# A change to a kernel

A Trainium2 kernel in raw Bass. Each change is traced through the code before it is run; then its result is given, and at the end why.

## The inputs

From the reference program:

~~~python
kernel_name = 'mk_sandwich_d1_jaxref_r2_2c6d74'
_drawn_inputs = setup_inputs
def setup_inputs(seed: int=0):
    np.random.seed(seed)
    _w = jnp.asarray
    def _L0_attn_setup():
        import jax, jax.numpy as jnp
        import numpy as np
        NUM_HEADS = 16
        key = jax.random.key(seed)
        ks = jax.random.split(key, 9)
        B, S, D = (2, 1024, 1024)
        scale = 1.0 / np.sqrt(D).astype(np.float32)
        x = jax.random.normal(ks[0], (B, S, D), jnp.float32)
        wq = jax.random.normal(ks[1], (D, D), jnp.float32) * scale
        wk = jax.random.normal(ks[2], (D, D), jnp.float32) * scale
        wv = jax.random.normal(ks[3], (D, D), jnp.float32) * scale
        wo = jax.random.normal(ks[4], (D, D), jnp.float32) * scale
        bq = jax.random.normal(ks[5], (D,), jnp.float32) * 0.02
        bk = jax.random.normal(ks[6], (D,), jnp.float32) * 0.02
        bv = jax.random.normal(ks[7], (D,), jnp.float32) * 0.02
        bo = jax.random.normal(ks[8], (D,), jnp.float32) * 0.02
        return {'x': x, 'wq': wq, 'bq': bq, 'wk': wk, 'bk': bk, 'wv': wv, 'bv': bv, 'wo': wo, 'bo': bo}
    _L0_attn_in = _L0_attn_setup()
    def _L0_ffn_setup():
        import jax, jax.numpy as jnp
        import numpy as np
        B, T, D = (4, 512, 1024)
        N, S, H = (8, 8, 8)
        ETA = 1.0
        key = jax.random.key(seed)
        ks = jax.random.split(key, 9)
        return {'x': jax.random.normal(ks[0], (B, T, D), jnp.float32), 'select_weight': jax.random.normal(ks[1], (N, D, S), jnp.float32) / D, 'select_mean_diff': jax.random.normal(ks[2], (N, D), jnp.float32) / D, 'imp_center': jax.random.normal(ks[3], (N,), jnp.float32), 'imp_slope': jax.random.normal(ks[4], (N,), jnp.float32) * 5.0, 'lora_update': jax.random.normal(ks[5], (N, D, H), jnp.float32) * 0.02, 'lora_degen': jax.random.normal(ks[6], (N, D, H), jnp.float32) * 0.02, 'bias_w': jax.random.normal(ks[7], (N, D), jnp.float32) * 0.02, 'debias_w': jax.random.normal(ks[8], (N, D), jnp.float32) * 0.02}
    _L0_ffn_in = _L0_ffn_setup()
    _d = {'L0_attn_x': _L0_attn_in['x'], 'L0_attn_wq': _L0_attn_in['wq'], 'L0_attn_bq': _L0_attn_in['bq'], 'L0_attn_wk': _L0_attn_in['wk'], 'L0_attn_bk': _L0_attn_in['bk'], 'L0_attn_wv': _L0_attn_in['wv'], 'L0_attn_bv': _L0_attn_in['bv'], 'L0_attn_wo': _L0_attn_in['wo'], 'L0_attn_bo': _L0_attn_in['bo'], 'L0_ffn_select_weight': _L0_ffn_in['select_weight'], 'L0_ffn_select_mean_diff': _L0_ffn_in['select_mean_diff'], 'L0_ffn_imp_center': _L0_ffn_in['imp_center'], 'L0_ffn_imp_slope': _L0_ffn_in['imp_slope'], 'L0_ffn_lora_update': _L0_ffn_in['lora_update'], 'L0_ffn_lora_degen': _L0_ffn_in['lora_degen'], 'L0_ffn_bias_w': _L0_ffn_in['bias_w'], 'L0_ffn_debias_w': _L0_ffn_in['debias_w']}
    _x0 = _d['L0_attn_x']
    _d['L0_attn_x'] = jax.random.normal(jax.random.fold_in(jax.random.key(seed), 1), (2, 2048, 1024), dtype=_x0.dtype)
    del _x0
    return _d
def setup_inputs(seed=0):
    import zlib
    import numpy as np
    out = dict(_drawn_inputs(seed))
    spreads = {}
    factors = {'L0_attn_bq': 4.513, 'L0_attn_bk': 8.0, 'L0_ffn_debias_w': 5.239}
    for name, (base, spread) in spreads.items():
        noise = np.random.default_rng([zlib.crc32(name.encode()), seed]).standard_normal(out[name].shape)
        drawn = base * np.exp(spread * noise) if base else spread * noise
        out[name] = jnp.asarray(drawn.astype(out[name].dtype))
    for name, factor in factors.items():
        out[name] = (out[name] * factor).astype(out[name].dtype)
    return out
~~~

## The kernel

This version passes the check below. Parts that the changes do not touch are left out, as marked.

~~~python
# ... lines 1 to 3 stand in the diff
ALU = mybir.AluOpType
ACT = mybir.ActivationFunctionType
F32 = mybir.dt.float32
F16 = mybir.dt.float16
BF16 = mybir.dt.bfloat16
AX_X = mybir.AxisListType.X
P = 128
B, S, D, H = 2, 2048, 1024, 16
HD = D // H
BH = B * H
KT = D // P
EPS = 1e-5
TOK = 512
SUB = TOK // P
NC = S // TOK
QT = S // P
# ... lines 20 to 26 stand in the diff
def project_phase(nc, x, w_qkv, b_cols, b_v, ident_in, q_scratch, k_scratch, v_scratch):
    with ExitStack() as ctx:
        sb = lambda name, shape, dt: ctx.enter_context(nc.sbuf_tensor(name, shape, dt))
        psum = lambda name, shape: ctx.enter_context(nc.psum_tensor(name, shape, F32))
        sem = lambda name: ctx.enter_context(nc.semaphore(name))
        NT = B * NC
        N_QK = 2 * D // P
        N_V = SUB * D // 512
        WRING = 3
        ident = sb("ident_a", [P, P], F32)
        bias_cols = sb("bias_cols", [P, N_QK], F32)
        bias_scaled = sb("bias_scaled", [P, N_QK], F32)
        bv_row = sb("bv_row", [P, D], F32)
        w_raw = sb("w_raw", [P, WRING, D], F32)
        w_hi = sb("w_hi", [P, 3, KT, D], F16)
        w_lo = sb("w_lo", [P, 3, KT, D], F16)
# ... lines 43 to 50 left out
        xt_hi = sb("xt_hi", [P, 2, KT, TOK], F16)
        xt_lo = sb("xt_lo", [P, 2, KT, TOK], F16)
        qk_full = sb("qk_full", [P, 4, TOK], F32)
        qk_split = sb("qk_split", [P, 4, 2, TOK], F16)
        v_full = sb("v_full", [P, 2, 512], F32)
        v_split = sb("v_split", [P, 2, H, 2, HD], F16)
        tr_ps = [psum(f"tr_ps{i}", [P, TOK]) for i in range(2)]
        qk_ps = [psum(f"qk_ps{i}", [P, TOK]) for i in range(4)]
        v_ps = [psum(f"v_ps{i}", [P, 512]) for i in range(2)]
        consts_loaded = sem("consts_loaded_a")
        set_done = sem("set_done_a")
# ... lines 62 to 95 left out
        block = ctx.enter_context(nc.Block())
        @block.sync
        def _(sp):
            sp.dma_start(x_in[:], x_view[0, 0]).then_inc(x_loaded, 16)
            sp.dma_start(ident[:], ident_in).then_inc(consts_loaded, 16)
# ... lines 101 to 132 left out
        def _(pool):
            nc.gpsimd.memset(eps[:], EPS).then_inc(set_done, 1)
            nc.gpsimd.memset(minus_half[:], -0.5).then_inc(set_done, 1)
            pool.wait_ge(set_done, 2)
# ... lines 137 to 140 left out
            def norm_scale(n):
                pool.wait_ge(moments_done, n + 1)
                nc.gpsimd.tensor_tensor(var_eps[:], moments[:, :, 1], eps[:], ALU.add).then_inc(var_done, 1)
# ... lines 144 to 152 left out
        def _(dve):
            dve.wait_ge(consts_loaded, 48)
            nc.vector.tensor_scalar(bias_scaled[:], bias_cols[:], QKV_SCALE, None, ALU.mult).then_inc(consts_scaled, 1)
            nc.vector.tensor_scalar(bv_row[:], bv_row[:], QKV_SCALE, None, ALU.mult).then_inc(consts_scaled, 1)
            def norm_stats(n):
                dve.wait_ge(x_loaded, 16 * n + 16)
                for s in range(SUB):
                    for h in range(2):
                        last = nc.vector.bn_stats(stats[:, s, h, :], x_in[:, s, h * 512:(h + 1) * 512])
                last.then_inc(stats_done, 1)
                dve.wait_ge(stats_done, 1)
                dve.sem_clear(stats_done)
                for s in range(SUB):
                    last = nc.vector.bn_aggr(moments[:, s, :], stats[:, s].rearrange("p h e -> p (h e)"))
                last.then_inc(moments_done, 1)
            def norm_apply(n):
# ... lines 169 to 171 left out
                for s in range(SUB):
                    nc.vector.tensor_scalar(x_norm[:, s, :], x_in[:, s, :], moments[:, s, 0:1], rstd[:, s:s + 1],
                                            ALU.subtract, ALU.mult).then_inc(x_norm_done, 1)
            def xt_low(n, b, k):
                dve.wait_ge(xt_hi_done, KT * n + k + 1)
                nc.vector.scalar_tensor_tensor(xt_lo[:, b, k, :], tr_ps[k % 2][:], X_SCALE, xt_hi[:, b, k, :],
                                               ALU.mult, ALU.subtract).then_inc(xt_lo_done, 1)
            def split_weight(m, k):
                n = m * KT + k
                dve.wait_ge(w_hi_done, n + 1)
                nc.vector.scalar_tensor_tensor(w_lo[:, m, k, :], w_raw[:, n % WRING, :], W_SCALE, w_hi[:, m, k, :],
                                               ALU.mult, ALU.subtract).then_inc(w_lo_done, 1)
            def step(n, c, b, first, last):
# ... lines 185 to 191 left out
                for j in range(N_QK):
# ... lines 193 to 195 left out
                    nc.vector.tensor_tensor(qk_split[:, j % 4, 1, :], qk_full[:, j % 4, :], qk_split[:, j % 4, 0, :],
                                            ALU.subtract).then_inc(qk_lo_done, 1)
# ... lines 198 to 204 left out
                def v_low(j):
# ... lines 206 to 208 left out
                    nc.vector.tensor_tensor(v_split[:, s % 2, heads, 1, :],
                                            v_full[:, j % 2, :].rearrange("p (h f) -> p h f", f=HD),
                                            v_split[:, s % 2, heads, 0, :], ALU.subtract).then_inc(v_lo_done, 1)
                for j in range(N_V):
# ... lines 213 to 216 left out
                    nc.vector.scalar_tensor_tensor(v_full[:, j % 2, :], v_ps[j % 2][:], PROJ_UNSCALE,
                                                   bv_row[:, half * 512:(half + 1) * 512],
                                                   ALU.mult, ALU.add).then_inc(v_full_done, 1)
# ... lines 220 to 225 left out
        def _(act):
            act.wait_ge(consts_scaled, 2)
            def xt_high(n, b, k):
                act.wait_ge(tr_done, KT * n + k + 1)
                nc.scalar.activation(xt_hi[:, b, k, :], tr_ps[k % 2][:], ACT.Copy, scale=X_SCALE).then_inc(
                    xt_hi_done, 1)
            def split_weight(m, k):
                n = m * KT + k
                act.wait_ge(w_loaded[n % WRING], 16 * (n // WRING + 1))
                nc.scalar.activation(w_hi[:, m, k, :], w_raw[:, n % WRING, :], ACT.Copy, scale=W_SCALE).then_inc(
                    w_hi_done, 1)
            def step(n, c, b, first, last):
# ... lines 238 to 242 left out
                for j in range(N_QK):
# ... lines 244 to 249 left out
                    nc.scalar.activation(qk_full[:, j % 4, :], qk_ps[j % 4][:], ACT.Identity,
                                         bias=bias_scaled[:, j:j + 1], scale=PROJ_UNSCALE).then_inc(qk_full_done, 1)
                    nc.scalar.activation(qk_split[:, j % 4, 0, :], qk_ps[j % 4][:], ACT.Identity,
                                         bias=bias_scaled[:, j:j + 1], scale=PROJ_UNSCALE).then_inc(qk_hi_done, 1)
                    if not last and j >= KT:
                        xt_high(n + 1, 1 - b, j - KT)
                for j in range(N_V):
# ... lines 257 to 261 left out
                    nc.scalar.activation(v_split[:, s % 2, heads, 0, :],
                                         v_full[:, j % 2, :].rearrange("p (h f) -> p h f", f=HD),
                                         ACT.Copy).then_inc(v_hi_done, 1)
            tiles(act, step)
        @block.tensor
        def _(pe):
            def transposes(n, k):
                if not isinstance(n, int) or n > 0 or k >= 2:
                    pe.wait_ge(xt_lo_done, KT * n + k - 1)
                for s in range(SUB):
                    last = nc.tensor.transpose(tr_ps[k % 2][:, s * P:(s + 1) * P], x_norm[:, s, k * P:(k + 1) * P],
                                               ident[:])
                last.then_inc(tr_done, 1)
            def step(n, c, b, first, last):
                if first:
# ... lines 277 to 281 left out
                for j in range(N_QK):
                    m, cols = j // KT, slice((j % KT) * P, (j % KT + 1) * P)
                    if first and j % KT == 0:
                        pe.wait_ge(w_lo_done, KT * (m + 1))
                    if not first or j >= 4:
                        pe.wait_ge(qk_hi_done, N_QK * n + j - 3)
                    for k in range(KT):
                        nc.tensor.matmul(qk_ps[j % 4][:], w_lo[:, m, k, cols], xt_hi[:, b, k, :], start=(k == 0),
                                         stop=False)
                        nc.tensor.matmul(qk_ps[j % 4][:], w_hi[:, m, k, cols], xt_lo[:, b, k, :], start=False,
                                         stop=False)
                        mm = nc.tensor.matmul(qk_ps[j % 4][:], w_hi[:, m, k, cols], xt_hi[:, b, k, :], start=False,
                                              stop=(k == KT - 1))
                    mm.then_inc(qk_ps_done, 1)
                    if not last and j >= KT:
                        if j == KT:
                            pe.wait_ge(x_norm_done, SUB * n + 2 * SUB)
                        transposes(n + 1, j - KT)
                if first:
                    pe.wait_ge(w_lo_done, 3 * KT)
                for j in range(N_V):
                    toks, cols = slice(j // 2 * P, (j // 2 + 1) * P), slice(j % 2 * 512, (j % 2 + 1) * 512)
                    if not first or j >= 2:
                        pe.wait_ge(v_full_done, N_V * n + j - 1)
                    for k in range(KT):
                        nc.tensor.matmul(v_ps[j % 2][:], xt_lo[:, b, k, toks], w_hi[:, 2, k, cols], start=(k == 0),
                                         stop=False)
                        nc.tensor.matmul(v_ps[j % 2][:], xt_hi[:, b, k, toks], w_lo[:, 2, k, cols], start=False,
                                         stop=False)
                        mm = nc.tensor.matmul(v_ps[j % 2][:], xt_hi[:, b, k, toks], w_hi[:, 2, k, cols], start=False,
# ... lines 312 to 397 stand in the diff
            sp.dma_start(ident[:], ident_in).then_inc(consts_loaded, 16)
# ... lines 399 to 653 stand in the diff
        sb = lambda name, shape, dt: ctx.enter_context(nc.sbuf_tensor(name, shape, dt))
        psum = lambda name, shape: ctx.enter_context(nc.psum_tensor(name, shape, F32))
        sem = lambda name: ctx.enter_context(nc.semaphore(name))
        NT = B * QT
        HALF = 512
        halves = [slice(0, HALF), slice(HALF, D)]
        SEL, LOW, DIF = slice(0, 64), slice(64, 128), slice(128, 136)
        ident = sb("ident_c", [P, P], F32)
        w_raw = sb("wo_raw", [P, 2, D], F32)
        w_hi = sb("wo_hi", [P, KT, D], F16)
        w_lo = sb("wo_lo", [P, KT, D], F16)
        bo_row = sb("bo_row", [P, D], F32)
        ffn_w = sb("ffn_w", [P, KT, FF], F32)
# ... lines 667 to 679 left out
        ot_hi = [sb(f"ot_hi{i}", [P, KT, P], F16) for i in range(2)]
        ot_lo = [sb(f"ot_lo{i}", [P, KT, P], F16) for i in range(2)]
# ... lines 682 to 710 left out
        set_done = sem("set_done_c")
# ... lines 712 to 763 left out
        block = ctx.enter_context(nc.Block())
        @block.sync
        def _(sp):
            def load(m, t, r):
                sp.dma_start(o_in[r][:].rearrange("p (h f) -> p h f", f=HD), o_view[r % 2, t]).then_inc(
                    tile_loaded[r], 16)
                sp.dma_start(x_in[r][:], x_view[r % 2, t]).then_inc(tile_loaded[r], 16)
            sp.dma_start(ident[:], ident_in).then_inc(consts_loaded, 16)
# ... lines 772 to 799 left out
        def _(pe):
            def transpose_attention(m, r):
                for h in range(2):
# ... lines 803 to 805 left out
                    for k in range(4):
                        at = slice((4 * h + k) * P, (4 * h + k + 1) * P)
                        tr = nc.tensor.transpose(ot_ps[h][:, k * P:(k + 1) * P], o_in[r][:, at], ident[:])
                    tr.then_inc(ot_ps_done, 1)
            def project(m, r, h):
# ... lines 811 to 814 left out
                for k in range(KT):
# ... lines 816 to 819 left out
                    mm = nc.tensor.matmul(proj_ps[h][:], ot_hi[r % 2][:, k, :], w_hi[:, k, halves[h]], start=False,
                                          stop=(k == KT - 1))
                mm.then_inc(proj_done, 1)
            def transpose_x2(m, r):
                pe.wait_ge(x2_done, m + 1)
                for h in range(2):
                    if h == 0 and (not isinstance(m, int) or m > 1):
                        pe.wait_ge(mixed_done, 2 * m - 2)
                    for k in range(4):
                        at = slice((4 * h + k) * P, (4 * h + k + 1) * P)
                        tr = nc.tensor.transpose(ffn_ps[h][:, k * P:(k + 1) * P], x2[r][:, at], ident[:])
                    tr.then_inc(x2t_ps_done, 1)
            def ffn_dots(m):
# ... lines 833 to 835 left out
                for k in range(KT):
                    mm = nc.tensor.matmul(dots_ps[:], x2t[:, k, :], ffn_w[:, k, :], start=(k == 0),
# ... lines 838 to 1094 left out
    q_scratch = nc.dram_tensor("q_scratch", (NC, BH, HD, 2, TOK), F16, kind="Internal").ap()
    k_scratch = nc.dram_tensor("k_scratch", (NC, BH, HD, 2, TOK), F16, kind="Internal").ap()
    v_scratch = nc.dram_tensor("v_scratch", (BH, P, QT, 2 * HD), F16, kind="Internal").ap()
# ... lines 1098 to 1101 left out
def kernel(L0_attn_x, L0_attn_wq, L0_attn_bq, L0_attn_wk, L0_attn_bk, L0_attn_wv, L0_attn_bv, L0_attn_wo, L0_attn_bo,
# ... lines 1103 to 1132 left out
    for name, array in arrays.items():
        array = np.ascontiguousarray(array)
        given[f"in_{name}"] = array
        aps.append(nc.dram_tensor(f"in_{name}", array.shape, mybir.dt.from_np(array.dtype), kind="ExternalInput").ap())
    aps.append(nc.dram_tensor("out", (B * S, D), F32, kind="ExternalOutput").ap())
# ... lines 1138 to 1140 left out
~~~

## The check

Each version is built for the chip and then run in the instruction-level simulator with its race detector on. The run must end, and the outputs must be finite and agree with the reference within bounds. A version can fail by a data race, a semaphore race, a deadlock, NaN or inf, wrong values, a read of memory that it has not written, or a refusal by the build. The simulator fills memory that was never written with NaN and refuses most reads of bytes that still belong to an earlier tile.

## Change 1, to the kernel above

~~~diff
--- before.py
+++ after.py
@@ -1,3 +1,4 @@
+import math
 from contextlib import ExitStack
 import concourse.bass as bass
 from concourse import mybir
@@ -20,7 +21,9 @@
 N_EXP, N_SEL, N_LOW = 8, 8, 8
 FF = N_EXP * N_SEL + N_EXP * N_LOW + N_EXP
 MIX = N_EXP * N_LOW + N_EXP
-X_SCALE, W_SCALE, QKV_SCALE, P_SCALE = 2.0 ** 4, 2.0 ** 8, 2.0 ** 3, 2.0 ** 15
+X_SCALE, W_SCALE, QKV_SCALE, P_SCALE = 2.0 ** 4, 2.0 ** 8, 2.0 ** 3, 2.0 ** 8
+LOG_P_SCALE = math.log(P_SCALE)
+MAX_SCALE = 2.0 ** 5
 PROJ_UNSCALE = QKV_SCALE / (X_SCALE * W_SCALE)
 SOFTMAX_SCALE = HD ** -0.5 / QKV_SCALE ** 2
 OUT_UNSCALE = 1.0 / (QKV_SCALE * W_SCALE)
@@ -312,86 +315,88 @@
                                               stop=(k == KT - 1))
                     mm.then_inc(v_ps_done, 1)
             tiles(pe, step)
-UNIT_KEYS = 8
-UNITS = []
-for t in range(QT):
-    cut = t + 1 if t < UNIT_KEYS else (t + 2) // 2
-    UNITS += [(t, k, n) for k, n in ((0, cut), (cut, t + 1 - cut)) if n]
-NU = len(UNITS)
-N_ONE = UNIT_KEYS
-N_TWO = QT - UNIT_KEYS
-GROUPS = []
-for u, (_, _, n) in enumerate(UNITS):
-    cut = n if n <= 4 else (n + 1) // 2
-    GROUPS += [(u, j, m) for j, m in ((0, cut), (cut, n - cut)) if m]
-NG = len(GROUPS)
-PT_SLOT = [2 * (u % 2) + (j > 0) for u, j, _ in GROUPS]
-UNIT_GROUPS = [[g for g in range(NG) if GROUPS[g][0] == u] for u in range(NU)]
+GQ = 4
+N_GROUPS = QT // GQ
+BANK = 512
+BANKS = []
+for g in range(N_GROUPS):
+    for kb in range(GQ * g + 1):
+        BANKS.append([(g, kb, GQ * g, 0)])
+    BANKS.append([(g, GQ * g + 1, GQ * g + 1, 0), (g, GQ * g + 3, GQ * g + 3, 3 * P)])
+    BANKS.append([(g, GQ * g + 2, GQ * g + 2, (1 - len(BANKS) % 2) * 2 * P)])
+NB = len(BANKS)
+NU = NB // 2
+FIRST_BANK = [min(b for b in range(NB) if BANKS[b][0][0] == g) for g in range(N_GROUPS)]
+LAST_BANK = [max(b for b in range(NB) if BANKS[b][0][0] == g) for g in range(N_GROUPS)]
+UNIT_COLS = [(BANKS[2 * u][0][3] if len(BANKS[2 * u]) == 1 else 0,
+              BANK + sum((GQ * g + GQ - t) * P for g, _, t, _ in BANKS[2 * u + 1])) for u in range(NU)]
+CHUNKS = [(t, k, min(GQ, t + 1 - k)) for t in range(QT) for k in range(0, t + 1, GQ)]
+N_CHUNKS = len(CHUNKS)
+CHUNK_SUM = [sum(c[2] for c in CHUNKS[:i + 1]) for i in range(N_CHUNKS)]
+CHUNK_UNIT = [(s - 1) * NU // CHUNK_SUM[-1] for s in CHUNK_SUM]
+LAST_CHUNK = [max(i for i in range(N_CHUNKS) if CHUNKS[i][0] // GQ == g) for g in range(N_GROUPS)]
+ROW_UNIT = [CHUNK_UNIT[i] + 1 for i in LAST_CHUNK]
+assert ROW_UNIT[-1] == NU and max(ROW_UNIT[:-1]) < NU
 HEAD_LOADS = 7
-MERGE = {"top": 2, "shrink": 4, "invert": 7, "scale": 9, "add": 16}
+SLOTS = 3
 def attend_phase(nc, q_scratch, k_scratch, v_scratch, o_scratch, ident_in, mask_in):
     with ExitStack() as ctx:
         sb = lambda name, shape, dt: ctx.enter_context(nc.sbuf_tensor(name, shape, dt))
         psum = lambda name, shape: ctx.enter_context(nc.psum_tensor(name, shape, F32))
         sem = lambda name: ctx.enter_context(nc.semaphore(name))
+        slots = range(SLOTS)
         ident = sb("ident_b", [P, P], F32)
-        ident16 = sb("ident16", [P, P], BF16)
+        ident_bf = sb("ident_bf", [P, P], BF16)
+        ident_f16 = sb("ident_f16", [P, P], F16)
         mask = sb("mask", [P, P], BF16)
-        q_hi2 = [sb(f"q_hi2_{i}", [P, S], F16) for i in range(2)]
-        q_lo2 = [sb(f"q_lo2_{i}", [P, S], F16) for i in range(2)]
-        k_both = [sb(f"k_both_{i}", [P, S], F16) for i in range(2)]
-        v_both = [sb(f"v_both_{i}", [P, QT, 2, HD], F16) for i in range(2)]
-        probs = [sb(f"probs{i}", [P, UNIT_KEYS * P], F32) for i in range(3)]
-        pt_hi = sb("pt_hi", [P, 4, 4 * P], F16)
-        pt_lo = sb("pt_lo", [P, 4, 4 * P], F16)
-        row_max = [sb(f"row_max{i}", [P, NU], F32) for i in range(2)]
-        neg_max = [sb(f"neg_max{i}", [P, NU], F32) for i in range(2)]
-        row_sum = [sb(f"row_sum{i}", [P, NU], F32) for i in range(2)]
-        o_unit = [sb(f"o_unit{i}", [P, NU, HD], F32) for i in range(2)]
-        o_head = [sb(f"o_head{i}", [P, QT, HD], F32) for i in range(2)]
-        neg_scale = sb("neg_scale", [P, 1], F32)
-        neg_top = sb("neg_top", [P, N_TWO], F32)
-        gap = sb("gap", [P, N_TWO, 2], F32)
-        shrink = sb("shrink", [P, N_TWO, 2], F32)
-        sum_part = sb("sum_part", [P, N_TWO, 2], F32)
-        sum_all = sb("sum_all", [P, QT], F32)
-        inv_sum = sb("inv_sum", [P, QT], F32)
-        weight = sb("weight", [P, NU], F32)
-        s_ps = [psum(f"s_ps{i}", [P, UNIT_KEYS * P]) for i in range(2)]
-        t_ps = [psum(f"t_ps{i}", [P, 4 * P]) for i in range(3)]
-        o_ps = psum("o_ps", [P, HD])
+        exp_bias = sb("exp_bias", [P, 1], F32)
+        q_hi2 = [sb(f"q_hi2_{i}", [P, S], F16) for i in slots]
+        k_both = [sb(f"k_both_{i}", [P, S], F16) for i in slots]
+        q_lo_max = [sb(f"q_lo_max_{i}", [P, S], F16) for i in slots]
+        k_hi_one = [sb(f"k_hi_one_{i}", [P, S], F16) for i in slots]
+        v_one = [sb(f"v_one_{i}", [P, QT, 2, HD + 1], F16) for i in slots]
+        probs = [sb(f"probs{i}", [P, 2 * BANK], F32) for i in range(3)]
+        p_hi = [sb(f"p_hi{i}", [P, 2 * BANK], F16) for i in range(3)]
+        p_lo = [sb(f"p_lo{i}", [P, 2 * BANK], F16) for i in range(3)]
+        chunk_max = sb("chunk_max", [P, N_GROUPS, GQ, N_GROUPS], F32)
+        group_max = sb("group_max", [P, N_GROUPS, GQ], F32)
+        max_cols = sb("max_cols", [P, GQ, HD + 1], F16)
+        inv_sum = sb("inv_sum", [P, GQ], F32)
+        o_head = [sb(f"o_head{i}", [P, QT, HD], F32) for i in slots]
+        st_ps = [psum(f"st_ps{i}", [P, 2 * BANK]) for i in range(2)]
+        max_ps = [psum(f"max_ps{i}", [P, BANK]) for i in range(2)]
+        row_ps = psum("row_ps", [P, BANK])
+        o_ps = psum("o_ps", [P, GQ, P])
         consts_loaded = sem("consts_loaded_b")
-        head_loaded = [sem(f"head_loaded{i}") for i in range(2)]
-        ident16_done = sem("ident16_done")
+        head_loaded = [sem(f"head_loaded{i}") for i in slots]
+        zero_done = sem("zero_done")
         set_done = sem("set_done_b")
-        s_done = sem("s_done")
-        max_done = sem("max_done")
-        neg_done = sem("neg_done")
+        chunk_ps_done = sem("chunk_ps_done")
+        chunk_done = sem("chunk_done")
+        group_max_done = sem("group_max_done")
+        max_cols_done = sem("max_cols_done")
+        row_ps_done = sem("row_ps_done")
+        row_done = sem("row_done")
+        st_done = sem("st_done")
         exp_done = sem("exp_done")
-        t_done = sem("t_done")
-        pt_hi_done = sem("pt_hi_done")
-        pt_lo_done = sem("pt_lo_done")
+        hi0_done = sem("hi0_done")
+        lo0_done = sem("lo0_done")
+        hi1_done = sem("hi1_done")
+        lo1_done = sem("lo1_done")
         pv_done = sem("pv_done")
-        o_unit_done = sem("o_unit_done")
-        top_done = sem("top_done")
-        gap_done = sem("gap_done")
-        shrink_done = sem("shrink_done")
-        part_done = sem("part_done")
-        sum_done = sem("sum_done")
         inv_done = sem("inv_done")
-        weight_done = sem("weight_done")
-        scaled_done = sem("scaled_done")
-        merged_done = sem("merged_done")
-        o_stored = [sem(f"o_stored{i}") for i in range(2)]
+        o_done = sem("o_done")
+        o_stored = [sem(f"o_stored{i}") for i in slots]
         def heads(eng, head):
             head(0, 0, 0, True, False)
-            with eng.Fori(0, BH // 2 - 1) as i:
-                head(2 * i + 1, 1, i, False, False)
-                head(2 * i + 2, 0, i + 1, False, False)
-            head(BH - 1, 1, BH // 2 - 1, False, True)
-        def t_bank(g):
-            u, j, _ = GROUPS[g]
-            return t_ps[2] if j else t_ps[u % 2]
+            with eng.Fori(0, (BH - 2) // SLOTS) as i:
+                head(3 * i + 1, 1, i, False, False)
+                head(3 * i + 2, 2, i, False, False)
+                head(3 * i + 3, 0, i + 1, False, False)
+            head(BH - 1, 1, BH // SLOTS, False, True)
+        def chunks(u):
+            return [i for i in range(N_CHUNKS) if CHUNK_UNIT[i] == u]
+        SETS = 4 * SLOTS + 4
         block = ctx.enter_context(nc.Block())
         @block.sync
         def _(sp):
@@ -399,255 +404,231 @@
             sp.dma_start(mask[:], mask_in).then_inc(consts_loaded, 16)
             def load(n, slot):
                 halves = (slice(0, HD), slice(HD, P))
-                for part, tile in ((0, q_hi2), (1, q_lo2)):
-                    for rows in halves:
-                        sp.dma_start(tile[slot][rows, :].rearrange("f (c n) -> f c n", c=NC),
-                                     q_scratch[:, n, :, part, :].rearrange("c f n -> f c n")).then_inc(
-                            head_loaded[slot], 16)
+                by_feature = lambda tile, rows: tile[slot][rows, :].rearrange("f (c n) -> f c n", c=NC)
+                q_part = lambda part: q_scratch[:, n, :, part, :].rearrange("c f n -> f c n")
+                k_part = lambda part: k_scratch[:, n, :, part, :].rearrange("c f n -> f c n")
                 for part, rows in enumerate(halves):
-                    sp.dma_start(k_both[slot][rows, :].rearrange("f (c n) -> f c n", c=NC),
-                                 k_scratch[:, n, :, part, :].rearrange("c f n -> f c n")).then_inc(
-                        head_loaded[slot], 16)
-                sp.dma_start(v_both[slot][:].rearrange("p t l f -> p (t l f)"),
-                             v_scratch[n].rearrange("p t e -> p (t e)")).then_inc(head_loaded[slot], 16)
+                    sp.dma_start(by_feature(q_hi2, rows), q_part(0)).then_inc(head_loaded[slot], 16)
+                    sp.dma_start(by_feature(k_both, rows), k_part(part)).then_inc(head_loaded[slot], 16)
+                sp.dma_start(by_feature(q_lo_max, halves[0]), q_part(1)).then_inc(head_loaded[slot], 16)
+                sp.dma_start(by_feature(k_hi_one, halves[0]), k_part(0)).then_inc(head_loaded[slot], 16)
+                sp.dma_start(v_one[slot][:, :, :, 0:HD], v_scratch[n].rearrange("p t (l f) -> p t l f", l=2)).then_inc(
+                    head_loaded[slot], 16)
             def store(n, slot):
-                sp.wait_ge(merged_done, 2 * n + 2)
+                sp.wait_ge(o_done, N_GROUPS * n + N_GROUPS)
                 sp.dma_start(o_scratch[n], o_head[slot][:].rearrange("p t f -> p (t f)")).then_inc(o_stored[slot], 16)
-            load(0, 0)
-            load(1, 1)
-            with sp.Fori(0, BH // 2 - 1) as i:
-                for slot in range(2):
-                    n = 2 * i + 2 + slot
-                    sp.wait_ge(pv_done, NU * n - NU)
-                    load(n, slot)
-                    store(n - 2, slot)
-            store(BH - 2, 0)
-            store(BH - 1, 1)
-            for slot in range(2):
-                sp.wait_ge(o_stored[slot], 16 * (BH // 2 + 1))
+            for n in range(SLOTS):
+                load(n, n)
+            store(0, 0)
+            load(SLOTS, 0)
+            with sp.Fori(0, (BH - 2) // SLOTS - 1) as i:
+                for r in range(SLOTS):
+                    store(3 * i + 1 + r, (1 + r) % SLOTS)
+                    load(3 * i + 1 + r + SLOTS, (1 + r) % SLOTS)
+            for n in range(BH - 4, BH):
+                store(n, n % SLOTS)
+                if n + SLOTS < BH:
+                    load(n + SLOTS, n % SLOTS)
+            for slot in slots:
+                sp.wait_ge(o_stored[slot], 16 * (len(range(slot, BH, SLOTS)) + 1))
         @block.tensor
         def _(pe):
-            def scores(u, n, slot, use):
-                t, k0, blocks = UNITS[u]
-                if u == 0:
+            def chunk_scores(i, n, slot, use):
+                t, k0, blocks = CHUNKS[i]
+                if i == 0:
                     pe.wait_ge(head_loaded[slot], 16 * HEAD_LOADS * use + 16 * HEAD_LOADS)
-                for j in range(0, blocks, 4):
-                    w = min(4, blocks - j) * P
-                    keys = slice((k0 + j) * P, (k0 + j) * P + w)
-                    dst = s_ps[u % 2][:, j * P:j * P + w]
-                    diagonal = k0 + j + w // P == t + 1
-                    nc.tensor.matmul(dst, q_lo2[slot][:, t * P:(t + 1) * P], k_both[slot][:, keys], start=True,
-                                     stop=False)
-                    mm = nc.tensor.matmul(dst, q_hi2[slot][:, t * P:(t + 1) * P], k_both[slot][:, keys], start=False,
-                                          stop=not diagonal)
-                    if diagonal:
-                        mm = nc.tensor.matmul(dst[:, w - P:w], ident16[:], mask[:], start=False, stop=True)
-                mm.then_inc(s_done, 1)
-            def transposes(g, n):
-                u, j, blocks = GROUPS[g]
-                if j == 0:
-                    pe.wait_ge(exp_done, NU * n + u + 1)
-                before = [x for x in range(NG) if t_bank(x) is t_bank(g)]
-                back = max([x for x in before if x < g], default=before[-1] - NG)
-                if not isinstance(n, int) or NG * n + back >= 0:
-                    pe.wait_ge(pt_lo_done, NG * n + back + 1)
-                for i in range(blocks):
-                    tr = nc.tensor.transpose(t_bank(g)[:, i * P:(i + 1) * P],
-                                             probs[u % 3][:, (j + i) * P:(j + i + 1) * P], ident[:])
-                tr.then_inc(t_done, 1)
-            def times_v(u, n, slot):
-                t, k0, blocks = UNITS[u]
-                if not isinstance(n, int) or NU * n + u > 0:
-                    pe.wait_ge(o_unit_done, NU * n + u)
-                for g in UNIT_GROUPS[u]:
-                    _, j, count = GROUPS[g]
-                    pe.wait_ge(pt_lo_done, NG * n + g + 1)
-                    for i in range(count):
-                        at = slice(i * P, (i + 1) * P)
-                        kb = k0 + j + i
-                        nc.tensor.matmul(o_ps[:], pt_lo[:, PT_SLOT[g], at], v_both[slot][:, kb, 0, :], start=(j + i == 0),
-                                         stop=False)
-                        nc.tensor.matmul(o_ps[:], pt_hi[:, PT_SLOT[g], at], v_both[slot][:, kb, 1, :], start=False,
-                                         stop=False)
-                        mm = nc.tensor.matmul(o_ps[:], pt_hi[:, PT_SLOT[g], at], v_both[slot][:, kb, 0, :], start=False,
-                                              stop=(j + i == blocks - 1))
+                if not isinstance(n, int) or N_CHUNKS * n + i >= 2:
+                    pe.wait_ge(chunk_done, N_CHUNKS * n + i - 1)
+                w = blocks * P
+                diagonal = k0 + blocks == t + 1
+                mm = nc.tensor.matmul(max_ps[i % 2][:, 0:w], q_hi2[slot][:, t * P:(t + 1) * P],
+                                      k_both[slot][:, k0 * P:k0 * P + w], start=True, stop=not diagonal)
+                if diagonal:
+                    mm = nc.tensor.matmul(max_ps[i % 2][:, w - P:w], ident_bf[:], mask[:], start=False, stop=True)
+                mm.then_inc(chunk_ps_done, 1)
+            def max_row(g, n):
+                pe.wait_ge(max_cols_done, N_GROUPS * n + g + 1)
+                if not isinstance(n, int) or N_GROUPS * n + g > 0:
+                    pe.wait_ge(row_done, N_GROUPS * n + g)
+                for b in range(GQ):
+                    mm = nc.tensor.matmul(row_ps[0:HD + 1, b * P:(b + 1) * P], max_cols[:, b, :], ident_f16[:],
+                                          start=True, stop=True)
+                mm.then_inc(row_ps_done, 1)
+            def scores(u, n, slot):
+                if not isinstance(n, int) or NU * n + u >= 2:
+                    pe.wait_ge(exp_done, NU * n + u - 1)
+                for b in (2 * u, 2 * u + 1):
+                    if b in FIRST_BANK:
+                        pe.wait_ge(row_done, N_GROUPS * n + BANKS[b][0][0] + 1)
+                    for g, kb, t, at in BANKS[b]:
+                        w = (GQ * g + GQ - t) * P
+                        at += b % 2 * BANK
+                        keys, queries = slice(kb * P, (kb + 1) * P), slice(t * P, t * P + w)
+                        dst = st_ps[u % 2][:, at:at + w]
+                        nc.tensor.matmul(dst, k_hi_one[slot][:, keys], q_lo_max[slot][:, queries], start=True, stop=False)
+                        mm = nc.tensor.matmul(dst, k_both[slot][:, keys], q_hi2[slot][:, queries], start=False,
+                                              stop=(kb != t))
+                        if kb == t:
+                            mm = nc.tensor.matmul(dst[:, 0:P], mask[:], ident_bf[:], start=False, stop=True)
+                mm.then_inc(st_done, 1)
+            def times_v(b, n, slot):
+                u = b // 2
+                pe.wait_ge((lo0_done, lo1_done)[b % 2], NU * n + u + 1)
+                first = b in FIRST_BANK
+                if first and (not isinstance(n, int) or N_GROUPS * n + BANKS[b][0][0] > 0):
+                    pe.wait_ge(o_done, N_GROUPS * n + BANKS[b][0][0])
+                for g, kb, t0, at in BANKS[b]:
+                    at += b % 2 * BANK
+                    for t in range(t0, GQ * g + GQ):
+                        rows = slice(at + (t - t0) * P, at + (t - t0 + 1) * P)
+                        dst = o_ps[:, t % GQ, 0:HD + 1]
+                        nc.tensor.matmul(dst, p_lo[u % 3][:, rows], v_one[slot][:, kb, 0, :], start=first, stop=False)
+                        first = False
+                        nc.tensor.matmul(dst, p_hi[u % 3][:, rows], v_one[slot][:, kb, 1, :], start=False, stop=False)
+                        mm = nc.tensor.matmul(dst, p_hi[u % 3][:, rows], v_one[slot][:, kb, 0, :], start=False,
+                                              stop=(b == LAST_BANK[g] or kb == t))
                 mm.then_inc(pv_done, 1)
             def head(n, slot, use, first, last):
-                if first:
-                    scores(0, n, slot, use)
-                    scores(1, n, slot, use)
+                after, before = (slot + 1) % SLOTS, (slot + 2) % SLOTS
                 for u in range(NU):
-                    transposes(UNIT_GROUPS[u][0], n)
-                    if u + 2 < NU:
-                        scores(u + 2, n, slot, use)
-                    elif not last:
-                        scores(u + 2 - NU, n + 1, 1 - slot, use + slot)
-                    for g in UNIT_GROUPS[u][1:]:
-                        transposes(g, n)
-                    if u >= 1:
-                        times_v(u - 1, n, slot)
+                    scores(u, n, slot)
+                    if u >= 2:
+                        times_v(2 * u - 4, n, slot)
                     elif not first:
-                        times_v(NU - 1, n - 1, 1 - slot)
+                        times_v(2 * u - 4 + NB, n - 1, before)
+                    if u == 0:
+                        max_row(N_GROUPS - 1, n)
+                    if not last:
+                        for g in range(N_GROUPS):
+                            if ROW_UNIT[g] == u:
+                                max_row(g, n + 1)
+                        for i in chunks(u):
+                            chunk_scores(i, n + 1, after, use + (slot == SLOTS - 1))
+                    if u >= 2:
+                        times_v(2 * u - 3, n, slot)
+                    elif not first:
+                        times_v(2 * u - 3 + NB, n - 1, before)
                 if last:
-                    times_v(NU - 1, n, slot)
+                    for b in range(NB - 4, NB):
+                        times_v(b, n, slot)
             pe.wait_ge(consts_loaded, 32)
-            pe.wait_ge(ident16_done, 1)
+            pe.wait_ge(set_done, SETS)
+            for i in range(N_CHUNKS):
+                chunk_scores(i, 0, 0, 0)
+                for g in range(N_GROUPS - 1):
+                    if i == LAST_CHUNK[g] + 1:
+                        max_row(g, 0)
             heads(pe, head)
         @block.vector
         def _(dve):
+            for i in slots:
+                nc.vector.memset(q_lo_max[i][HD:P, :], 0.0).then_inc(set_done, 1)
+                nc.vector.memset(k_hi_one[i][HD:P, :], 0.0).then_inc(zero_done, 1)
+                nc.vector.memset(v_one[i][:, :, 0, HD:HD + 1], 1.0).then_inc(set_done, 1)
+                nc.vector.memset(v_one[i][:, :, 1, HD:HD + 1], 0.0).then_inc(set_done, 1)
+            dve.wait_ge(zero_done, SLOTS)
+            for i in slots:
+                nc.vector.memset(k_hi_one[i][HD:HD + 1, :], MAX_SCALE).then_inc(set_done, 1)
+            nc.vector.memset(max_cols[:], 0.0).then_inc(set_done, 1)
+            nc.vector.memset(exp_bias[:], LOG_P_SCALE).then_inc(set_done, 1)
             dve.wait_ge(consts_loaded, 32)
-            nc.vector.tensor_copy(ident16[:], ident[:]).then_inc(ident16_done, 1)
-            def maximum(u, n, slot):
-                dve.wait_ge(s_done, NU * n + u + 1)
-                nc.vector.tensor_reduce(row_max[slot][:, u:u + 1], s_ps[u % 2][:, 0:UNITS[u][2] * P], AX_X,
-                                        ALU.max).then_inc(max_done, 1)
-            def low_part(g, n):
-                dve.wait_ge(pt_hi_done, NG * n + g + 1)
-                w = GROUPS[g][2] * P
-                nc.vector.scalar_tensor_tensor(pt_lo[:, PT_SLOT[g], 0:w], t_bank(g)[:, 0:w], P_SCALE, pt_hi[:, PT_SLOT[g], 0:w],
-                                               ALU.mult, ALU.subtract).then_inc(pt_lo_done, 1)
-            def merge_top(n, slot):
-                dve.wait_ge(neg_done, NU * n + NU)
-                nm = neg_max[slot][:, N_ONE:NU].rearrange("p (t h) -> p t h", h=2)
-                nc.vector.tensor_tensor(neg_top[:], nm[:, :, 0], nm[:, :, 1], ALU.min).then_inc(top_done, 1)
-            def invert(n):
-                dve.wait_ge(sum_done, 2 * n + 2)
-                nc.vector.reciprocal(inv_sum[:], sum_all[:]).then_inc(inv_done, 1)
+            nc.vector.tensor_copy(ident_bf[:], ident[:]).then_inc(set_done, 1)
+            nc.vector.tensor_copy(ident_f16[:], ident[:]).then_inc(set_done, 1)
+            dve.wait_ge(set_done, SETS)
+            def maxima(i, n):
+                t, k0, blocks = CHUNKS[i]
+                dve.wait_ge(chunk_ps_done, N_CHUNKS * n + i + 1)
+                nc.vector.tensor_reduce(chunk_max[:, t // GQ, t % GQ, k0 // GQ:k0 // GQ + 1], max_ps[i % 2][:, 0:blocks * P],
+                                        AX_X, ALU.max).then_inc(chunk_done, 1)
+                g = t // GQ
+                if i == LAST_CHUNK[g]:
+                    dve.wait_ge(chunk_done, N_CHUNKS * n + i + 1)
+                    nc.vector.tensor_reduce(group_max[:, g, :], chunk_max[:, g, :, 0:g + 1], AX_X, ALU.max).then_inc(
+                        group_max_done, 1)
+                    dve.wait_ge(group_max_done, N_GROUPS * n + g + 1)
+                    if not isinstance(n, int) or N_GROUPS * n + g > 0:
+                        dve.wait_ge(row_ps_done, N_GROUPS * n + g)
+                    nc.vector.tensor_scalar(max_cols[:, :, HD], group_max[:, g, :], -1.0 / MAX_SCALE, None,
+                                            ALU.mult).then_inc(max_cols_done, 1)
+            def split_bank1(u, n):
+                cols = slice(BANK, UNIT_COLS[u][1])
+                dve.wait_ge(exp_done, NU * n + u + 1)
+                if not isinstance(n, int) or NU * n + u >= 3:
+                    dve.wait_ge(pv_done, NB * n + 2 * u - 4)
+                nc.vector.tensor_copy(p_hi[u % 3][:, cols], probs[u % 3][:, cols]).then_inc(hi1_done, 1)
+                dve.wait_ge(hi1_done, NU * n + u + 1)
+                nc.vector.tensor_tensor(p_lo[u % 3][:, cols], probs[u % 3][:, cols], p_hi[u % 3][:, cols],
+                                        ALU.subtract).then_inc(lo1_done, 1)
+            def output(g, n, slot, use):
+                dve.wait_ge(pv_done, NB * n + LAST_BANK[g] + 1)
+                nc.vector.reciprocal(inv_sum[:], o_ps[:, :, HD]).then_inc(inv_done, 1)
+                dve.wait_ge(inv_done, N_GROUPS * n + g + 1)
+                if g == 0:
+                    dve.wait_ge(o_stored[slot], 16 * use + 16)
+                nc.vector.tensor_tensor(o_head[slot][:, GQ * g:GQ * g + GQ, :], o_ps[:, :, 0:HD],
+                                        inv_sum[:].unsqueeze(2).broadcast_to([P, GQ, HD]), ALU.mult).then_inc(o_done, 1)
             def head(n, slot, use, first, last):
-                if first:
-                    maximum(0, n, slot)
-                    maximum(1, n, slot)
                 for u in range(NU):
-                    low_part(UNIT_GROUPS[u][0], n)
-                    if u + 2 < NU:
-                        maximum(u + 2, n, slot)
-                    elif not last:
-                        maximum(u + 2 - NU, n + 1, 1 - slot)
-                    for g in UNIT_GROUPS[u][1:]:
-                        low_part(g, n)
-                    if u == MERGE["top"] and not first:
-                        merge_top(n - 1, 1 - slot)
-                    if u == MERGE["invert"] and not first:
-                        invert(n - 1)
+                    if not last:
+                        for i in chunks(u):
+                            maxima(i, n + 1)
+                    split_bank1(u, n)
+                    for g in range(N_GROUPS):
+                        if LAST_BANK[g] // 2 + 2 == u:
+                            output(g, n, slot, use)
+                        if LAST_BANK[g] // 2 + 2 == u + NU and not first:
+                            output(g, n - 1, (slot + 2) % SLOTS, use - (slot == 0))
                 if last:
-                    merge_top(n, slot)
-                    invert(n)
+                    output(N_GROUPS - 1, n, slot, use)
+            for i in range(N_CHUNKS):
+                maxima(i, 0)
             heads(dve, head)
         @block.scalar
         def _(act):
-            def exponentials(u, n, slot):
-                act.wait_ge(neg_done, NU * n + u + 1)
-                if u == 0 and (not isinstance(n, int) or n >= 2):
-                    act.wait_ge(merged_done, 2 * n - 2)
-                w = UNITS[u][2] * P
-                nc.scalar.activation(probs[u % 3][:, 0:w], s_ps[u % 2][:, 0:w], ACT.Exp, bias=neg_max[slot][:, u:u + 1],
-                                     scale=SOFTMAX_SCALE, accum_out=row_sum[slot][:, u:u + 1]).then_inc(exp_done, 1)
-            def high_part(g, n):
-                act.wait_ge(t_done, NG * n + g + 1)
-                w = GROUPS[g][2] * P
-                nc.scalar.activation(pt_hi[:, PT_SLOT[g], 0:w], t_bank(g)[:, 0:w], ACT.Copy, scale=P_SCALE).then_inc(
-                    pt_hi_done, 1)
-            def output(u, n, slot):
-                act.wait_ge(pv_done, NU * n + u + 1)
-                nc.scalar.activation(o_unit[slot][:, u, :], o_ps[:], ACT.Copy, scale=1.0 / P_SCALE).then_inc(
-                    o_unit_done, 1)
-            def shrink_factors(n):
-                act.wait_ge(gap_done, n + 1)
-                nc.scalar.activation(shrink[:], gap[:], ACT.Exp).then_inc(shrink_done, 1)
+            act.wait_ge(set_done, SETS)
+            def max_row(g, n, slot):
+                act.wait_ge(row_ps_done, N_GROUPS * n + g + 1)
+                nc.scalar.activation(q_lo_max[slot][HD:HD + 1, g * BANK:(g + 1) * BANK], row_ps[HD:HD + 1, :],
+                                     ACT.Copy).then_inc(row_done, 1)
+            def exponentials(u, n):
+                act.wait_ge(st_done, NU * n + u + 1)
+                if not isinstance(n, int) or NU * n + u >= 3:
+                    act.wait_ge(lo0_done, NU * n + u - 2)
+                    act.wait_ge(lo1_done, NU * n + u - 2)
+                cols = slice(*UNIT_COLS[u])
+                nc.scalar.activation(probs[u % 3][:, cols], st_ps[u % 2][:, cols], ACT.Exp, bias=exp_bias[:],
+                                     scale=SOFTMAX_SCALE).then_inc(exp_done, 1)
+            def high_bank0(u, n):
+                act.wait_ge(exp_done, NU * n + u + 1)
+                if not isinstance(n, int) or NU * n + u >= 3:
+                    act.wait_ge(pv_done, NB * n + 2 * u - 4)
+                cols = slice(UNIT_COLS[u][0], BANK)
+                nc.scalar.activation(p_hi[u % 3][:, cols], probs[u % 3][:, cols], ACT.Copy).then_inc(hi0_done, 1)
             def head(n, slot, use, first, last):
-                if first:
-                    exponentials(0, n, slot)
                 for u in range(NU):
-                    if u >= 2:
-                        output(u - 2, n, slot)
-                    elif not first:
-                        output(NU - 2 + u, n - 1, 1 - slot)
-                    high_part(UNIT_GROUPS[u][0], n)
-                    if u + 1 < NU:
-                        exponentials(u + 1, n, slot)
-                    elif not last:
-                        exponentials(0, n + 1, 1 - slot)
-                    for g in UNIT_GROUPS[u][1:]:
-                        high_part(g, n)
-                    if u == MERGE["shrink"] and not first:
-                        shrink_factors(n - 1)
-                if last:
-                    output(NU - 2, n, slot)
-                    output(NU - 1, n, slot)
-                    shrink_factors(n)
+                    exponentials(u, n)
+                    high_bank0(u, n)
+                    if u == 0:
+                        max_row(N_GROUPS - 1, n, slot)
+                    if not last:
+                        for g in range(N_GROUPS):
+                            if ROW_UNIT[g] == u:
+                                max_row(g, n + 1, (slot + 1) % SLOTS)
+            for g in range(N_GROUPS - 1):
+                max_row(g, 0, 0)
             heads(act, head)
         @block.gpsimd
         def _(pool):
-            nc.gpsimd.memset(neg_scale[:], -SOFTMAX_SCALE).then_inc(set_done, 1)
-            pool.wait_ge(set_done, 1)
-            for slot in range(2):
+            for slot in slots:
                 pool.sem_inc(o_stored[slot], 16)
-            def negate(u, n, slot):
-                pool.wait_ge(max_done, NU * n + u + 1)
-                nc.gpsimd.tensor_tensor(neg_max[slot][:, u:u + 1], row_max[slot][:, u:u + 1], neg_scale[:],
-                                        ALU.mult).then_inc(neg_done, 1)
-            pairs = lambda x: x[:, N_ONE:NU].rearrange("p (t h) -> p t h", h=2)
-            def merge_gap(n, slot):
-                pool.wait_ge(top_done, n + 1)
-                nc.gpsimd.tensor_tensor(gap[:], neg_top[:].unsqueeze(2).broadcast_to([P, N_TWO, 2]),
-                                        pairs(neg_max[slot]), ALU.subtract).then_inc(gap_done, 1)
-            def merge_part(n, slot):
-                pool.wait_ge(shrink_done, n + 1)
-                nc.gpsimd.tensor_tensor(sum_part[:], shrink[:], pairs(row_sum[slot]), ALU.mult).then_inc(part_done, 1)
-            def merge_sum(n, slot):
-                pool.wait_ge(part_done, n + 1)
-                nc.gpsimd.tensor_tensor(sum_all[:, N_ONE:QT], sum_part[:, :, 0], sum_part[:, :, 1],
-                                        ALU.add).then_inc(sum_done, 1)
-                nc.gpsimd.tensor_copy(sum_all[:, 0:N_ONE], row_sum[slot][:, 0:N_ONE]).then_inc(sum_done, 1)
-            def merge_weight(n, slot):
-                pool.wait_ge(inv_done, n + 1)
-                nc.gpsimd.tensor_tensor(pairs(weight), shrink[:],
-                                        inv_sum[:, N_ONE:QT].unsqueeze(2).broadcast_to([P, N_TWO, 2]),
-                                        ALU.mult).then_inc(weight_done, 1)
-                nc.gpsimd.tensor_copy(weight[:, 0:N_ONE], inv_sum[:, 0:N_ONE]).then_inc(weight_done, 1)
-            def merge_scale(n, slot, use, piece):
-                at = slice(4 * piece, 4 * piece + 4)
-                if piece == 0:
-                    pool.wait_ge(weight_done, 2 * n + 2)
-                    pool.wait_ge(o_unit_done, NU * n + NU)
-                    pool.wait_ge(o_stored[slot], 16 * use + 16)
-                out = o_head[slot][:, at, :] if 4 * piece < N_ONE else o_unit[slot][:, at, :]
-                nc.gpsimd.tensor_tensor(out, o_unit[slot][:, at, :], weight[:, at].unsqueeze(2).broadcast_to([P, 4, HD]),
-                                        ALU.mult).then_inc(scaled_done, 1)
-            def merge_add(n, slot, piece):
-                if piece == 0:
-                    pool.wait_ge(scaled_done, NU // 4 * n + NU // 4)
-                both = o_unit[slot][:, N_ONE + 8 * piece:N_ONE + 8 * piece + 8, :].rearrange(
-                    "p (t h) f -> p t h f", h=2)
-                nc.gpsimd.tensor_tensor(o_head[slot][:, N_ONE + 4 * piece:N_ONE + 4 * piece + 4, :], both[:, :, 0],
-                                        both[:, :, 1], ALU.add).then_inc(merged_done, 1)
-            def merge_step(u, n, slot, use):
-                if u == MERGE["top"] + 1:
-                    merge_gap(n, slot)
-                if u == MERGE["shrink"] + 1:
-                    merge_part(n, slot)
-                if u == MERGE["shrink"] + 2:
-                    merge_sum(n, slot)
-                if u == MERGE["invert"] + 1:
-                    merge_weight(n, slot)
-                if 0 <= u - MERGE["scale"] < NU // 4:
-                    merge_scale(n, slot, use, u - MERGE["scale"])
-                if 0 <= u - MERGE["add"] < 2:
-                    merge_add(n, slot, u - MERGE["add"])
+            def low_bank0(u, n):
+                pool.wait_ge(hi0_done, NU * n + u + 1)
+                cols = slice(UNIT_COLS[u][0], BANK)
+                nc.gpsimd.tensor_tensor(p_lo[u % 3][:, cols], probs[u % 3][:, cols], p_hi[u % 3][:, cols],
+                                        ALU.subtract).then_inc(lo0_done, 1)
             def head(n, slot, use, first, last):
-                if first:
-                    negate(0, n, slot)
-                    negate(1, n, slot)
                 for u in range(NU):
-                    if u + 2 < NU:
-                        negate(u + 2, n, slot)
-                    elif not last:
-                        negate(u + 2 - NU, n + 1, 1 - slot)
-                    if not first:
-                        merge_step(u, n - 1, 1 - slot, use - 1 + slot)
-                if last:
-                    for u in range(NU):
-                        merge_step(u, n, slot, use)
+                    low_bank0(u, n)
             heads(pool, head)
 def finish_phase(nc, x, o_scratch, wo, b_o, ident_in, ffn_in, ffn_probe, ffn_mix, own_in, rank_in, center, slope, out):
     with ExitStack() as ctx:
~~~

### Trace

1. Hunks.
- Imports and constants: `math`, `P_SCALE` = 2^8, `LOG_P_SCALE`, `MAX_SCALE` = 32.
- Tables: `BANKS`, `UNIT_COLS`, `CHUNKS`, `ROW_UNIT`, `SLOTS` = 3.
- Allocations: three-slot q, k, v and `o_head` tiles; `probs`/`p_hi`/`p_lo` rings; PSUM `st_ps`, `max_ps`, `row_ps`, `o_ps`; new semaphores; `SETS`.
- SP: seven loads per head, stores gated on `o_done`.
- PE: `chunk_scores`, `max_row`, transposed `scores`, `times_v`.
- DVE: memsets, `maxima`, `split_bank1`, `output`. ACT: `max_row`, `exponentials`, `high_bank0`. Pool: `low_bank0`; the merge chain and its waits are gone.

2. Tables. Groups hold 3, 7, 11, 15 banks: NB = 36, NU = 18, FIRST_BANK = [0,3,10,21], LAST_BANK = [2,9,20,35]. N_CHUNKS = 40, LAST_CHUNK = [3,11,23,39], with sums 10, 36, 78, 136. Their units are 1, 4, 10, 17, so ROW_UNIT = [2,5,11,18] and the assert holds. Since 18 divides by 2 and 3, and 40 by 2, the rings line up across heads.

3. Space. PSUM: 2×2 + 2 + 1 + 1 = 8 banks, exactly full. SBUF per partition: 48 KiB for q and k, 12480 bytes for v, 36 KiB for the probability rings and `o_head`, far below the limit.

4. Does Exp read unwritten PSUM? Unit 0 covers 0:1024; bank 1 is 384 + 128 columns. In unit 1, bank 2 sits at 256 with width 256, and the columns are (256, 1024). In unit 4, bank 9 sits at 0, giving (0, 768). Unit 10 matches unit 1, and unit 17 matches unit 4. Reads equal writes. `chunk_max[:, g, :, 0:g + 1]` is full, because every tile of group g has g+1 chunks.

5. Setup. `set_done` gets 3×3 + 3 + 4 = 16 = `SETS`, and PE, ACT and DVE wait for 16. The `MAX_SCALE` memset follows `wait_ge(zero_done, SLOTS)`. DMAs write partitions 0:64 of `q_lo_max` and `k_hi_one` and columns 0:64 of `v_one`; the memsets touch partitions 64:128 and column 64, which are other bytes. Offsets of 130 bytes are multiples of the fp16 element size. Pool touches only SBUF.

6. Do the written-bits survive? In a paired score bank the first group, mask included, ends before the second `start=True`. In `o_ps`, only the first matmul of a group has `start=True`. The Trainium skill, PSUM — Partial Sum Buffer, states that later writers on disjoint columns then find clear bits and overwrite, and that the last flag changes nothing. Key block 0 covers all four tiles. On the chip, tile 4g+3 adding after its `stop` is therefore sound. The `row_ps` matmuls never accumulate.

7. Loads and stores. PE runs head 0, heads 1–30 in ten trips, then head 31 (slot 1, use 10). SP loads 0–3, then 4–30 in nine trips, then 31, and stores 0–31. Final waits count 11, 11, 10 stores plus the primer from `sem_inc`. For the next head, slot 1 use i leads to slot 2 use i, slot 2 to slot 0 use i+1, slot 0 use i+1 to slot 1 use i+1; each wait is 112×(use+1). Can load n+3 overwrite live operands? It follows `wait_ge(o_done, N_GROUPS * n + N_GROUPS)`, which follows `pv_done` 36n+36. The Trainium skill, TensorE: Matmul & The Clock Gate, states that matmuls end in program order, so every reader of head n is finished. `o_head` is rewritten after `o_stored` ≥ 16·use+16.

8. Probability rings. `scores(u)` waits `exp_done` ≥ 18n+u−1, so unit u−2 has left `st_ps`. `exponentials(u)` waits both low parts ≥ u−2, which frees `probs` of unit u−3. Both `p_hi` writers wait `pv_done` ≥ 36n+2u−4: for u = 3 that is 2, banks 0 and 1 of unit 0; for u = 0 it is bank 31 of the previous head, unit 15. Pool's `p_lo` write inherits this through `hi0_done`, DVE's through program position and `hi1_done`.

9. Maximum path. `max_ps[i % 2]` is reused after `chunk_done` ≥ 40n+i−1. The two same-engine reads after writes have waits on `chunk_done` and `group_max_done`. `max_cols` is rewritten after `row_ps_done` ≥ 4n+g, and `row_ps` after `row_done` ≥ 4n+g. That `row_ps_done` wait also orders the next write of `group_max` behind its reader, through `max_cols_done`. Could ACT's write to partition 64 of `q_lo_max` meet a reader? Earlier readers belong to head n−3 and precede the matmul that raises `row_ps_done`. Later readers wait `row_done` ≥ 4n+g+1 at FIRST_BANK and read only group g's columns.

10. `o_ps` and `inv_sum`. `output` waits `pv_done` ≥ 36n+LAST_BANK+1; the next group's first bank waits `o_done` ≥ 4n+g. The next reciprocal sits behind that chain, so the earlier read of `inv_sum` has completed.

11. Is there a cycle? Outputs fall at DVE units 3, 6, 12 and unit 1 of the next head. PE at u = 3 issues `times_v(2)`, chunks, then `times_v(3)`, which needs output 0; DVE reaches it after `maxima` and `split_bank1(3)`, whose inputs precede that point. Output 1 needs `times_v(9)`, issued at u = 6 after chunks whose maxima DVE runs before the output. `times_v(21)` at u = 12 repeats the first pattern, and `times_v(0)` at u = 2 follows the output at u = 1. Rows for head n+1 come at u = 2, 5, 11, each one unit after its last chunk; row 3 comes at u = 0 and is needed at u = 10. In the prologue `max_row(0, 0)` follows chunk 4 and needs maxima up to 3; DVE's wait for 3 at chunk 39 is met after chunk 24. The last head drains banks 32–35. No cycle forms.

12. Values. The score is k_hi·q_lo + 32·(−max/32) + (k_hi + k_lo)·q_hi. `matmul(dst, mask, ident_bf)` gives the transposed mask, right for the key-by-query layout; the mask values are built in omitted lines. Raw scores carry a factor 64 and reach a few thousand, so max/32 is near 100, with rounding of about 1 to 2 raw, below 0.004 after the scale 1/512. That shift cancels in the ratio. Probabilities peak near 256, inside fp16. Column 64 sums p_lo·1 + p_hi·0 + p_hi·1. The output keeps the factor 8 of v that `OUT_UNSCALE` removes. The omitted lines of `finish_phase` cannot be checked for a use of `P_SCALE`.

13. Weighing. No fault is certain, and none was followed to a failure. The riskiest new access is the shared `o_ps` bank, four accumulations under one start flag with DVE reading between groups, closed by `pe.wait_ge(o_done, N_GROUPS * n + BANKS[b][0][0])`. The remaining risk lies in build checks on the 65-column operands and the strided v load. The version is expected to pass.

Verdict before the run: it passes the check (chance of passing: 80 in 100).

### Result

The version failed with a data race.

~~~text
RaceCondition: Single-core race (core 0)
WRITE(v_one_0) without proper synchronization with prior op WRITE(v_one_0) which is DVE instruction #477, but this WRITE is only synchronized with DVE instructions through #474. The current op is SDMA packets on HWDGE queue of SP (qSPDynamicHW) engines 0,1,2,3,4,5,6,7,8,9,10,11,12,13,14,15 (#203 on engine 0).
The two writes touch different bytes of one aligned 4-byte SBUF block, which the hardware read-modify-writes as a unit.
Prior Instruction I-8628 : DVE Memset out=[dt.float16@v_one_0_set+64:[[2080, 128], [130, 16]]] mode=Const constant=15360  update:S[set_done_b]++1
Current Instruction I-4614 :  SP DMACopy out=[dt.float16@v_one_0_set:[[2080, 128], [65, 32], [1, 64]]] in=[dt.float16@v_scratch_set:[[64, 4096], [1, 1], [1, 64]]] queue=qSPDynamicHW mode=Copy oob_is_err=True cce_op=AluOpType.bypass single_packet=False ant_dge_precooked=False  update:S[head_loaded0]+=16
~~~

## Why change 1 failed

Another version passed the same check. Against the failing version (the hunks that bear on the fault; 2 others are left out):

~~~diff
--- before.py
+++ after.py
@@ -354,13 +354,14 @@
         k_both = [sb(f"k_both_{i}", [P, S], F16) for i in slots]
         q_lo_max = [sb(f"q_lo_max_{i}", [P, S], F16) for i in slots]
         k_hi_one = [sb(f"k_hi_one_{i}", [P, S], F16) for i in slots]
-        v_one = [sb(f"v_one_{i}", [P, QT, 2, HD + 1], F16) for i in slots]
+        v_one = [sb(f"v_one_{i}", [P, QT, 2, HD + 2], F16) for i in slots]
         probs = [sb(f"probs{i}", [P, 2 * BANK], F32) for i in range(3)]
         p_hi = [sb(f"p_hi{i}", [P, 2 * BANK], F16) for i in range(3)]
         p_lo = [sb(f"p_lo{i}", [P, 2 * BANK], F16) for i in range(3)]
         chunk_max = sb("chunk_max", [P, N_GROUPS, GQ, N_GROUPS], F32)
         group_max = sb("group_max", [P, N_GROUPS, GQ], F32)
         max_cols = sb("max_cols", [P, GQ, HD + 1], F16)
+        zeros = sb("zeros", [P, BANK], F16)
         inv_sum = sb("inv_sum", [P, GQ], F32)
         o_head = [sb(f"o_head{i}", [P, QT, HD], F32) for i in slots]
         st_ps = [psum(f"st_ps{i}", [P, 2 * BANK]) for i in range(2)]
@@ -477,16 +478,17 @@
                 first = b in FIRST_BANK
                 if first and (not isinstance(n, int) or N_GROUPS * n + BANKS[b][0][0] > 0):
                     pe.wait_ge(o_done, N_GROUPS * n + BANKS[b][0][0])
+                if first:
+                    nc.tensor.matmul(o_ps[:], zeros[:, 0:P], zeros[:], start=True, stop=False)
                 for g, kb, t0, at in BANKS[b]:
                     at += b % 2 * BANK
                     for t in range(t0, GQ * g + GQ):
                         rows = slice(at + (t - t0) * P, at + (t - t0 + 1) * P)
                         dst = o_ps[:, t % GQ, 0:HD + 1]
-                        nc.tensor.matmul(dst, p_lo[u % 3][:, rows], v_one[slot][:, kb, 0, :], start=first, stop=False)
-                        first = False
-                        nc.tensor.matmul(dst, p_hi[u % 3][:, rows], v_one[slot][:, kb, 1, :], start=False, stop=False)
-                        mm = nc.tensor.matmul(dst, p_hi[u % 3][:, rows], v_one[slot][:, kb, 0, :], start=False,
-                                              stop=(b == LAST_BANK[g] or kb == t))
+                        nc.tensor.matmul(dst, p_lo[u % 3][:, rows], v_one[slot][:, kb, 0, 0:HD + 1], start=False, stop=False)
+                        nc.tensor.matmul(dst, p_hi[u % 3][:, rows], v_one[slot][:, kb, 1, 0:HD + 1], start=False, stop=False)
+                        mm = nc.tensor.matmul(dst, p_hi[u % 3][:, rows], v_one[slot][:, kb, 0, 0:HD + 1], start=False,
+                                              stop=(b == LAST_BANK[g] and t == GQ * g + GQ - 1))
                 mm.then_inc(pv_done, 1)
             def head(n, slot, use, first, last):
                 after, before = (slot + 1) % SLOTS, (slot + 2) % SLOTS
~~~

`v_one` has shape `[P, QT, 2, HD + 1]` in fp16, so each part is 65 elements, 130 bytes. `memset(v_one[i][:, :, 0, HD:HD + 1], 1.0)` writes element 64, bytes 128–129 (I-8628, offset 64, step 130). The load `dma_start(v_one[slot][:, :, :, 0:HD], ...)` writes runs of 64 at step 65 (I-4614), so its second run starts at bytes 130–131. Both lie in the aligned block 128–131. SP issues `load(n, n)` for the first slots without waiting on `set_done`, and DVE does not wait on `head_loaded` before its memsets, so nothing orders the writes.

The deciding rule comes from the message: an aligned 4-byte SBUF block is read-modify-written as a unit, so an engine write and a DMA write that nothing orders must not share one. The `0.0` memset has the same defect: element 129 shares block 256–259 with element 128 of the load.

The repair is `HD + 2`: parts become 132 bytes, each run fills 32 whole blocks, and column 64 shares its block only with padding. The `0:HD + 1` slices keep the padding unread. The hunks shown add no wait between the two writers; the writes no longer share a block, which is a cure.

By the message a chip could lose either write (not run). The Trainium skill, DMA: Bandwidth & Descriptors, says that transfers under 512 bytes read-modify-write, without giving the unit; these runs are 128 bytes.

The trace in hindsight. Step 5 visited the pair and closed it wrongly: "the memsets touch partitions 64:128 and column 64, which are other bytes. Offsets of 130 bytes are multiples of the fp16 element size." It named no wait between the writers and assumed that disjoint bytes are enough. Element alignment makes an operand legal; it does not separate concurrent writers. The odd width `HD + 1` showed the fault: 130 is not a multiple of 4, so column 64 of part 0 and column 0 of part 1 fall in one block. The claim holds only for `q_lo_max` and `k_hi_one`, where the writers use different partitions.

Step 13 inherited the error, ranking `o_ps` as riskiest and treating the strided v load only as a build risk. The counts in steps 2 to 4, 7, 8 and 11 recount correctly. Step 6 on the single start flag was not run; the passing version opens each group with a matmul of `zeros` instead. The trace named no second fault.

To carry over. When a constant column is memset beside 2-byte columns that a DMA fills, with no wait between the two, work out the byte offsets and check that no aligned 4-byte SBUF block holds bytes of both writers. An odd row width such as `HD + 1` in fp16 is the sign to look for.
